# A change to a kernel

A Trainium2 kernel in raw Bass. Each change is traced through the code before it is run; then its result is given, and at the end why.

## The inputs

From the reference program:

~~~python
kernel_name = 'mk_recurrent_d1_jaxref_r8_d548a4'
~~~

The reference program's inputs, by name, type and shape:

~~~text
L0_attn_X: float32 [4, 1024, 128]
L0_attn_Wq: float32 [128, 1024]
L0_attn_Wk: float32 [128, 1024]
L0_attn_Wv: float32 [128, 1024]
L0_attn_Wpost: float32 [1024, 128]
L0_ffn_weight: float32 [128, 128]
L0_ffn_bias: float32 [128]
~~~

## The kernel

This version passes the check below. Parts that the changes do not touch are left out, as marked.

~~~python
from contextlib import ExitStack
import concourse.bass as bass
from concourse import mybir
def gated_attention_kernel(nc, x, wq, wk, wv, wpost, ffn_w, ffn_b, ident_in, neg_eye_in, out):
    F32, F32R = mybir.dt.float32, mybir.dt.float32r
    ALU, ACT, AX = mybir.AluOpType, mybir.ActivationFunctionType, mybir.AxisListType
    P = 128
    B, S, D = x.shape
    HD = wq.shape[1]
    DH = 64
    HP = HD // (2 * DH)
    NP = B * HP
    NT = B * S // P
    KT = S // P
    HALF = 512
    NS = 2 * NP
    QT = HALF // P
    NB = S // P
    QBK = 4
    LN_EPS, Q_EPS, Q_MAX, QB = 1e-5, 1e-30, 7.5, 32
    att_d = nc.dram_tensor("att_scratch", (NP, P, S), F32, kind="Internal").ap()
    x_t = x.rearrange("b (t p) d -> p (b t) d", p=P)
    out_t = out.rearrange("b (t p) d -> p (b t) d", p=P)
    def extras(s, r):
        n, half = s // 2, s % 2
        before, behind = [], []
        if half == 0:
            if n + 1 < NP and r < 2:
                before.append(("qk"[r], n + 1, 0))
                behind.append(("qk"[r], n + 1, 1))
            if r == 2 and n > 0:
                behind.append(("turn_x", n - 1))
            if r == 3 and n > 0:
                before.append(("ffn", n - 1))
        else:
            if n + 1 < NP and r == 0:
                before.append(("v", n + 1, 0))
                behind.append(("v", n + 1, 1))
            if r == 1 and n == 0:
                before.append(("w",))
            if r == 1 and n % HP in (4, 5) and n // HP + 1 < B:
                behind.append(("x", n // HP + 1, n % HP - 4))
        if r == 2 - half and s > 0:
            before.append(("den", s - 1))
        if r == 2 and half == 1:
            before.append(("quant", n))
        if r == 3 and s + 1 < NS:
            behind.append(("turn", s + 1))
        return before, behind
    FILLS = [("v", 0, 0), ("v", 0, 1), ("turn", 0)]
    for s in range(NS):
        for r in range(4):
            for part in extras(s, r):
                FILLS += part
    FILLS += [("den", NS - 1), ("turn_x", NP - 1), ("ffn", NP - 1)]
    number = {use: i for i, use in enumerate(FILLS)}
    fill_number = {use: i for i, use in enumerate(u for u in FILLS if u[0] != "quant")}
    own = [slice(0, DH), slice(DH, P)]
    halves = (slice(0, HALF), slice(HALF, S))
    with ExitStack() as ctx:
        sb = lambda n, s, d=F32: ctx.enter_context(nc.sbuf_tensor(n, s, d))
        sem = lambda n: ctx.enter_context(nc.semaphore(n))
        w_q, w_k, w_v = (sb(f"w_{n}", [P, HD]) for n in "qkv")
        xT = [sb(f"xTs{b}", [P, S]) for b in range(B)]
        with ExitStack() as rounded:
            sbr = lambda n, s: rounded.enter_context(nc.sbuf_tensor(n, s, F32R))
# ... lines 67 to 69 left out
        q_hi_back, q_lo_back, k_hi_back = ([sb(f"{n}_back{z}", [P, S]) for z in (0, 1)] for n in ("q_hi", "q_lo", "k_hi"))
# ... lines 71 to 73 left out
        vals = [sb(f"vals{z}", [P, KT, P]) for z in (0, 1)]
# ... lines 75 to 79 left out
        half_maxes = sb("half_maxes", [P, 2, QT, 2])
# ... lines 81 to 91 left out
        quant = [sb(f"quant{z}", [P, D]) for z in (0, 1)]
# ... lines 93 to 95 left out
        ffn_wT = sb("ffn_wT", [P, D])
        quant_T = sb("quant_T", [P, D])
# ... lines 98 to 107 left out
        TC = HALF // P
        NC = NT // TC
        scores = [ctx.enter_context(nc.psum_tensor(f"scores{u}", [P, 2, HALF], F32)) for u in (0, 1)]
        acc = ctx.enter_context(nc.psum_tensor("acc", [P, HALF], F32))
        peaks = ctx.enter_context(nc.psum_tensor("peaks", [P, 2, HALF], F32))
        extra = ctx.enter_context(nc.psum_tensor("extra", [P, HALF], F32))
# ... lines 114 to 126 left out
        post_done, post_read, res_step, result_done, written = (sem(k) for k in ("post_done", "post_read", "res_step", "result_done", "written"))
        consts_set = sem("consts_set")
        first_filled = sem("first_filled")
        extra_filled, extra_read = sem("extra_filled"), sem("extra_read")
        peaks_filled, peaks_read = sem("peaks_filled"), sem("peaks_read")
        maxima_ready = sem("maxima_ready")
        highs_ready, lows_ready = sem("highs_ready"), sem("lows_ready")
        scores_ready, probs_ready, probs_summed = sem("scores_ready"), sem("probs_ready"), sem("probs_summed")
# ... lines 135 to 138 left out
        N_SET = 5
        first = {("x", 0, 0): scores[0][:, 0, :], ("q", 0, 0): acc[:, :], ("k", 0, 0): extra[:, :],
                 ("x", 0, 1): scores[0][:, 1, :], ("q", 0, 1): scores[1][:, 0, :], ("k", 0, 1): scores[1][:, 1, :]}
        FIRST = list(first)
        FIRST_PEAKS = (0, 2, 4, 6, 1, 3, 5, 7)
        parts = [(0, 0, NB // 2), (0, NB // 2, NB // 2)] + [(b, 0, NB) for b in range(1, B)]
        def part_of(b, k):
            return k if b == 0 else b + 1
        def high_number(use):
            name, n, half = use
            return 4 * n + 1 + ("qk".index(name) + 2 * half if n == 0 else 2 * "qk".index(name) + half)
        def above(eng, s, value):
            if value > 0:
                eng.wait_ge(s, value)
        def is_filled(eng, use):
            if use in first:
                eng.wait_ge(first_filled, FIRST.index(use) + 1)
            else:
                eng.wait_ge(extra_filled, fill_number[use] + 1)
        def bank(use):
            return first.get(use, extra[:, :])
        def is_read(eng, use):
            eng.wait_ge(extra_read, number[use] + 1)
        @block.sync
        def _(sp):
            def load_x(b):
                sp.dma_start(x_in[:, :, :], x[b].rearrange("(t p) d -> p t d", p=P)).then_inc(x_loaded, 16)
# ... lines 166 to 176 left out
            def load_next_x(b):
                sp.wait_ge(xn_ready, 2 * b)
                load_x(b)
            def store_att(s):
                p, cols = s // 2, halves[s % 2]
                sp.wait_ge(normalised, s + 1)
                sp.dma_start(att_d[p, :, cols], att[p % HP][:, cols]).then_inc(stored[p % HP], 16)
            def load_att(p):
                sp.dma_start(home[p], att_d[p, :, :]).then_inc(att_loaded[p], 16)
            def load_x_back(c):
                sp.dma_start(x_back[c].rearrange("p (t d) -> p t d", d=D), x_t[:, c * TC:(c + 1) * TC, :]).then_inc(x_loaded_back[c], 16)
# ... lines 188 to 199 left out
            sp.dma_start(wp, wpost.rearrange("(h p) d -> p h d", p=P)).then_inc(wp_loaded, 16)
            sp.wait_ge(scores_ready, KT * (NS - 2))
            sp.wait_ge(pv_done, KT * (NS - 2))
            for p in range(HP, HP + 5):
                load_att(p)
            sp.wait_ge(scores_ready, KT * NS)
            for c in (0, 1):
                load_x_back(c)
            for p in range(HP + 5, 2 * HP):
                load_att(p)
            sp.wait_ge(pv_done, KT * NS)
            sp.wait_ge(probs_summed, (KT - 1) * NS)
            for p in range(2 * HP, 3 * HP):
                load_att(p)
            for c in (2, 3):
                load_x_back(c)
            sp.wait_ge(normalised, NS)
            for c in range(4, NC):
                load_x_back(c)
# ... lines 219 to 223 left out
        def _(pe):
# ... lines 225 to 227 left out
            def fill(use):
                if use in first:
                    return first[use], first_filled
                above(pe, extra_read, number[use])
                return extra[:, :], extra_filled
            def has_xT(b, half):
                if b == 0:
                    pe.wait_ge(xT_ready, half + 1)
                else:
                    is_read(pe, ("x", b, 1))
            def project(use):
                name, n, half = use
                z, at = n % 2, (n % HP) * P
                w, filled = fill(use)
                pe.wait_ge(w_loaded if n > 0 else w0_loaded, 48)
                has_xT(n // HP, half)
                weights = w_q if name == "q" else w_k
                for h in (0, 1):
                    last = mm(w[own[h], :], weights[:, at + h * DH:at + (h + 1) * DH], xT[n // HP][:, halves[half]],
                              start=True, stop=True, tile_position=col[h])
                last.then_inc(filled, 1)
            def project_v(use):
                _, n, half = use
                at = (n % HP) * P
                w, filled = fill(use)
                pe.wait_ge(w_loaded if n > 0 else w0_loaded, 48)
                has_xT(n // HP, 1)
                for t in range(QT):
                    for h in (0, 1):
                        tokens = half * HALF + t * P + h * DH
                        last = mm(w[own[h], t * P:(t + 1) * P], xT[n // HP][:, tokens:tokens + DH], w_v[:, at:at + P],
                                  start=True, stop=True, tile_position=col[h])
                last.then_inc(filled, 1)
            def transpose_x(use):
                _, b, half = use
# ... lines 263 to 274 left out
            def turn(use):
                w, filled = fill(use)
                pe.wait_ge(maxima_ready, use[1] + 1)
                for h in (0, 1):
                    last = mm(w[own[h], 0:P], maxes[:, h, :], ident[:, :], start=True, stop=True, tile_position=col[h])
                last.then_inc(filled, 1)
            def turn_square(use, src):
# ... lines 282 to 286 left out
                nc.tensor.transpose(w[:, 0:P], src, ident[:, :]).then_inc(filled, 1)
            def ffn(use):
                w, filled = fill(use)
                is_read(pe, ("turn_x", use[1]))
                mm(w[:, 0:D], quant_T[:, :], ffn_wT[:, :], start=True, stop=True).then_inc(filled, 1)
            def run(use):
                kind = use[0]
                if kind in ("q", "k"):
                    project(use)
                elif kind == "v":
                    project_v(use)
                elif kind == "x":
                    transpose_x(use)
                elif kind == "den":
                    sums(use)
                elif kind == "turn":
                    turn(use)
                elif kind == "turn_x":
                    turn_square(use, quant[use[1] % 2][:, :])
                elif kind == "quant":
                    pass
                elif kind == "w":
                    turn_square(use, ffn_wq[:, :])
                else:
                    ffn(use)
            def peak(s, f):
                n, z = s // 2, (s // 2) % 2
                t, keys = (s % 2) * QT + f // 2, halves[f % 2]
                if s % 2 == 0 and f == 0:
                    pe.wait_ge(highs_ready, 4 * n + 4)
                above(pe, peaks_read, 8 * s + f)
                for h in (0, 1):
                    last = mm(peaks[:, h, :], q_hi[z][own[h], t * P:(t + 1) * P], k_hi[z][own[h], keys],
                              start=True, stop=True, tile_position=row[h])
                last.then_inc(peaks_filled, 1)
            def score(s, j):
                z, qs, ks = (s // 2) % 2, halves[s % 2], slice(j * P, (j + 1) * P)
                if j == 0 and s == 0:
                    pe.wait_ge(peaks_read, 8)
                if j == 0 and s < 2:
                    pe.wait_ge(lows_ready, 4)
                elif j == 0:
                    is_read(pe, ("k", s // 2, 1))
                above(pe, probs_ready, 8 * s + j - 1)
                w = scores[j % 2]
                for left, right, begins in ((k_hi, q_hi, True), (k_hi, q_lo, False), (k_lo, q_hi, False)):
                    for h in (0, 1):
                        mm(w[:, h, :], left[z][own[h], ks], right[z][own[h], qs], start=begins, stop=False, tile_position=row[h])
                if j == 0:
                    is_read(pe, ("turn", s))
                for h in (0, 1):
                    last = mm(w[:, h, :], ones_r[own[h], :], max_rows[s % 2][own[h], :], start=False, stop=True, tile_position=row[h])
                last.then_inc(scores_ready, 1)
            def weigh(s, j):
                if j == 0:
                    above(pe, acc_read, s)
                    is_read(pe, ("v", s // 2, 1))
                pe.wait_ge(probs_ready, 8 * s + j + 1)
                for h in (0, 1):
                    last = mm(acc[own[h], :], vals[(s // 2) % 2][:, j, own[h]], probs[j][:, h, :],
                              start=(j == 0), stop=(j == KT - 1), tile_position=col[h])
                last.then_inc(pv_done, 1)
            def first_peak(i):
                f = FIRST_PEAKS[i]
                keys = halves[f % 2]
                pe.wait_ge(highs_ready, 2 if f % 2 == 0 else 4)
                above(pe, peaks_read, i - 1)
                for h in (0, 1):
                    last = mm((peaks if i % 2 == 0 else scores[0])[:, h, :], q_hi[0][own[h], f // 2 * P:(f // 2 + 1) * P],
                              k_hi[0][own[h], keys], start=True, stop=True, tile_position=row[h])
                last.then_inc(peaks_filled, 1)
            pe.wait_ge(ident_loaded, 16)
            transpose_x(("x", 0, 0))
# ... lines 360 to 365 left out
            for i in range(1, 6):
                first_peak(i)
            pe.wait_ge(lows_ready, 4)
            project_v(("v", 0, 0))
            first_peak(6)
            project_v(("v", 0, 1))
            first_peak(7)
            pe.wait_ge(consts_set, N_SET)
            turn(("turn", 0))
            for s in range(NS):
                for r in range(4):
                    before, behind = extras(s, r)
                    if s + 1 < NS:
                        peak(s + 1, 2 * r)
                    score(s, 2 * r)
                    score(s, 2 * r + 1)
                    if s + 1 < NS:
                        peak(s + 1, 2 * r + 1)
                    for use in before:
                        run(use)
                    if r > 0:
                        weigh(s, 2 * r - 2)
                        weigh(s, 2 * r - 1)
                    elif s > 0:
                        weigh(s - 1, 6)
                        weigh(s - 1, 7)
                    for use in behind:
                        run(use)
            weigh(NS - 1, 6)
            weigh(NS - 1, 7)
            def post(p, half):
                b, h = p // HP, p % HP
                for t in range(TC):
                    for i in (0, 1):
                        tokens = half * HALF + t * P + i * DH
                        last = mm(scores[b % 2][own[i], half, t * D:(t + 1) * D], home[p][:, tokens:tokens + DH], wp[:, h, :],
                                  start=(h == 0 and t == 0), stop=(h == HP - 1 and t == TC - 1), tile_position=col[i])
                if h == HP - 1:
                    last.then_inc(post_done, 1)
            pe.wait_ge(wp_loaded, 16)
            pe.wait_ge(probs_ready, KT * NS)
            for p in range(HP):
                pe.wait_ge(gelu_done, p + 1)
# ... lines 409 to 419 left out
        def _(act):
            sa = nc.scalar
            def negate_means(p):
                b, t0, nt = parts[p]
                act.wait_ge(summed, p + 1)
                sa.activation(stats[:, 5, b, t0:t0 + nt], stats[:, 0, b, t0:t0 + nt], ACT.Copy, scale=-1.0 / D).then_inc(means_ready, 1)
            def centre(p):
                b, t0, nt = parts[p]
                act.wait_ge(means_ready, p + 1)
                for t in range(t0, t0 + nt):
                    last = sa.activation(x_in[:, t, :], x_in[:, t, :], ACT.Identity, bias=stats[:, 5, b, t:t + 1])
                last.then_inc(centred, 1)
            def square(p):
                b, t0, nt = parts[p]
                act.wait_ge(centred, p + 1)
                sa.activation(squares[:, t0:t0 + nt, :], x_in[:, t0:t0 + nt, :], ACT.Square).then_inc(squared, 1)
            def root(p):
                b, t0, nt = parts[p]
                act.wait_ge(var_summed, p + 1)
                var = stats[:, 1, b, t0:t0 + nt]
                sa.activation(var, var, ACT.Identity, scale=1.0 / D, bias=eps[:, :]).then_inc(var_ready, 1)
                act.wait_ge(var_ready, p + 1)
                sa.activation(stats[:, 2, b, t0:t0 + nt], var, ACT.Sqrt).then_inc(root_ready, 1)
            def scale_rows(b, part):
                act.wait_ge(refined, 4 * part_of(b, 0) + 4)
                for t in range(4 * part, 4 * part + 4):
                    last = sa.activation(xn[b][:, t, :], x_in[:, t, :], ACT.Copy, scale=stats[:, 3, b, t:t + 1])
                last.then_inc(xn_ready, 1)
            def unscale(t):
                act.wait_ge(block_inverses, t // NB + 1)
                act.wait_ge(extra_read, number["quant", t])
                for c in range(QBK):
                    last = sa.activation(extra[:, 2 * P + c * QB:2 * P + (c + 1) * QB], xn[t // NB][:, t % NB, c * QB:(c + 1) * QB],
                                         ACT.Copy, scale=blk_inv[:, t, c:c + 1])
                last.then_inc(unscaled, 1)
            def gates(b):
                for t in range(b * NB, (b + 1) * NB):
                    is_read(act, ("ffn", t))
                sa.activation(gate[:, b * NB:(b + 1) * NB, :], gate[:, b * NB:(b + 1) * NB, :], ACT.Silu).then_inc(gated, 1)
            def gelu(p):
                if p < NP - HP:
                    act.wait_ge(att_loaded[p], 16)
                else:
                    act.wait_ge(normalised, 2 * p + 2)
                sa.activation(home[p], home[p], ACT.Gelu).then_inc(gelu_done, 1)
            def copy_xT(use):
                _, b, half = use
                is_filled(act, use)
                sa.copy(xT[b][:, halves[half]], bank(use)).then_inc(xT_ready, 1)
            def copy_xT_later(use):
                _, b, half = use
                is_filled(act, use)
                sa.copy(xT[b][:, halves[half]], bank(use)).then_inc(extra_read, 1)
            def high(use):
                name, n, half = use
                is_filled(act, use)
                dst = (q_hi if name == "q" else k_hi)[n % 2]
                sa.copy(dst[:, halves[half]], bank(use)).then_inc(highs_ready, 1)
            def copy_v(use):
                _, n, half = use
                is_filled(act, use)
                sa.copy(vals[n % 2][:, half * QT:(half + 1) * QT, :].rearrange("p t e -> p (t e)"), bank(use)).then_inc(extra_read, 1)
            def copy_sums(s):
                above(act, normalised, s - 1)
                is_filled(act, ("den", s))
                sa.copy(inv[s % 2][:, :], extra[:, :]).then_inc(extra_read, 1)
            def copy_square(use, dst):
                is_filled(act, use)
                sa.copy(dst[:, :], extra[:, 0:P]).then_inc(extra_read, 1)
            def copy_acc(s):
                act.wait_ge(pv_done, 8 * s + 8)
                above(act, normalised, s - 1)
                sa.copy(raw[s % 2][:, :], acc[:, :]).then_inc(acc_read, 1)
            def exps(s, j):
                act.wait_ge(scores_ready, 8 * s + j + 1)
                if s > 0:
                    act.wait_ge(pv_done, 8 * (s - 1) + j + 1)
                    act.wait_ge(probs_summed, 7 * (s - 1) + max(1, j))
                sa.activation(probs[j][:, :, :], scores[j % 2][:, :, :], ACT.Exp, scale=DH ** -0.5).then_inc(probs_ready, 1)
            act.wait_ge(consts_set, N_SET)
            sa.activation(spare[:, :], eps[:, :], ACT.Sqrt)
# ... lines 501 to 511 left out
            for s in range(NS):
                n, half = s // 2, s % 2
                ahead = n + 1 < NP
                later = n // HP + 1
                for r in range(4):
                    exps(s, 2 * r)
                    exps(s, 2 * r + 1)
                    if r == 0:
                        if ahead and half == 0:
                            high(("q", n + 1, 0))
                        if ahead and half == 1:
                            copy_v(("v", n + 1, 0))
                        if s > 0:
                            copy_acc(s - 1)
                        if ahead and half == 0:
                            high(("q", n + 1, 1))
                        if ahead and half == 1:
                            copy_v(("v", n + 1, 1))
                    if r == 1:
                        if ahead and half == 0:
                            high(("k", n + 1, 0))
                            high(("k", n + 1, 1))
                        if half == 1 and n == 0:
                            copy_square(("w",), ffn_wT)
                        if half == 1:
                            copy_sums(s - 1)
                        if half == 1 and n % HP in (4, 5) and later < B:
                            copy_xT_later(("x", later, n % HP - 4))
                    if r == 2:
                        if s > 0 and half == 0:
                            copy_sums(s - 1)
                        if half == 0 and n > 0:
                            copy_square(("turn_x", n - 1), quant_T)
                    if half == 1 and r == 1:
                        unscale(n)
                    if half == 0 and r == 3 and n % HP == 1 and n > 1:
                        gates(n // HP - 1)
                    if later < B:
                        if half == 0 and r == 3 and n % HP == 2:
                            negate_means(part_of(later, 0))
                            centre(part_of(later, 0))
                        if half == 1 and r == 2 and n % HP == 2:
                            square(part_of(later, 0))
                        if half == 0 and r == 3 and n % HP == 3:
                            root(part_of(later, 0))
                        if half == 1 and r > 1 and n % HP == 3:
                            scale_rows(later, r - 2)
            copy_acc(NS - 1)
            for p in range(HP):
                gelu(p)
# ... lines 562 to 569 left out
        def _(pool):
            gp = nc.gpsimd
            gp.memset(ones[:, :], 1.0).then_inc(consts_set, 1)
            gp.memset(ones_r[:, :].bitcast(F32), 1.0).then_inc(consts_set, 1)
            gp.memset(maxes[:, :, :], 0.0).then_inc(consts_set, 1)
            gp.memset(exponent[:, :].bitcast(mybir.dt.int32), 0x7F800000).then_inc(consts_set, 1)
            gp.memset(eps[:, :], LN_EPS).then_inc(consts_set, 1)
            def normalise(s):
                pool.wait_ge(inverted, 4 * s + 4)
                pool.wait_ge(acc_read, s + 1)
                p = s // 2
                above(pool, stored[p % HP], 32 * (p // HP))
                gp.tensor_tensor(att[p % HP][:, halves[s % 2]], raw[s % 2][:, :], inv[s % 2][:, :], ALU.mult).then_inc(normalised, 1)
            def refine(p):
                b, t0, nt = parts[p]
                var, r, t = (stats[:, k, b, t0:t0 + nt] for k in (1, 3, 4))
                pool.wait_ge(inverse_ready, p + 1)
                gp.tensor_tensor(t, r, r, ALU.mult).then_inc(refined, 1)
                pool.wait_ge(refined, 4 * p + 1)
                gp.tensor_tensor(t, t, var, ALU.mult).then_inc(refined, 1)
                pool.wait_ge(refined, 4 * p + 2)
                gp.tensor_scalar(t, t, -0.5, 1.5, ALU.mult, ALU.add).then_inc(refined, 1)
                pool.wait_ge(refined, 4 * p + 3)
                gp.tensor_tensor(r, r, t, ALU.mult).then_inc(refined, 1)
            def floor_blocks(b):
                blocks = blk_max[:, b * NB:(b + 1) * NB, :]
                pool.wait_ge(block_maxima, b + 1)
                gp.tensor_scalar(blocks, blocks, 1.0 / Q_MAX, Q_EPS, ALU.mult, ALU.max).then_inc(block_scales, 1)
            refine(0)
            refine(1)
            for s in range(NS):
                later = s // 2 // HP + 1
                for j in range(1, KT):
                    if s == 0 and j == 7:
                        floor_blocks(0)
                    if later < B and s % 2 == 1:
                        if s // 2 % HP == 3 and j == 5:
                            refine(part_of(later, 0))
                        if s // 2 % HP == 4 and j == 7:
                            floor_blocks(later)
                    pool.wait_ge(probs_ready, 8 * s + j + 1)
                    if j == 1 and s > 1:
                        is_filled(pool, ("den", s - 2))
                    if j > 1:
                        pool.wait_ge(probs_summed, 7 * s + j - 1)
                    before = probs[0] if j == 1 else prob_sum[s % 2]
                    gp.tensor_tensor(prob_sum[s % 2][:, :, :], before[:, :, :], probs[j][:, :, :], ALU.add).then_inc(probs_summed, 1)
                    if j == 5 and s > 1:
                        normalise(s - 2)
            normalise(NS - 2)
            normalise(NS - 1)
        @block.vector
        def _(dve):
            v = nc.vector
            def sum_rows(p):
                b, t0, nt = parts[p]
                if b == 0:
                    dve.wait_ge(x0_loaded[p], 16)
                else:
                    dve.wait_ge(x_loaded, 16 * b)
                v.tensor_reduce(stats[:, 0, b, t0:t0 + nt], x_in[:, t0:t0 + nt, :], AX.X, ALU.add).then_inc(summed, 1)
            def sum_squares(p):
                b, t0, nt = parts[p]
                dve.wait_ge(squared, p + 1)
                v.tensor_reduce(stats[:, 1, b, t0:t0 + nt], squares[:, t0:t0 + nt, :], AX.X, ALU.add).then_inc(var_summed, 1)
            def invert_root(p):
                b, t0, nt = parts[p]
                dve.wait_ge(root_ready, p + 1)
                v.reciprocal(stats[:, 3, b, t0:t0 + nt], stats[:, 2, b, t0:t0 + nt]).then_inc(inverse_ready, 1)
            def centre_first(p):
                _, t0, nt = parts[p]
                rows = x_in[:, t0:t0 + nt, :]
                dve.wait_ge(means_ready, p + 1)
                v.tensor_tensor(rows, rows, stats[:, 5, 0, t0:t0 + nt].unsqueeze(2).broadcast_to([P, nt, D]), ALU.add).then_inc(centred, 1)
# ... lines 644 to 648 left out
            def block_max(b):
                dve.wait_ge(xn_ready, 2 * b + 2)
                v.tensor_reduce(blk_max[:, b * NB:(b + 1) * NB, :].rearrange("p t c -> p (t c)"),
                                xn[b][:, :, :].rearrange("p t (c q) -> p (t c) q", q=QB), AX.X, ALU.max,
                                apply_absolute_value=True).then_inc(block_maxima, 1)
            def block_inverse(b):
                ts = slice(b * NB, (b + 1) * NB)
                dve.wait_ge(block_scales, b + 1)
                v.reciprocal(blk_inv[:, ts, :], blk_max[:, ts, :]).then_inc(block_inverses, 1)
            n_blocks = [0]
            def block_step(ins):
                n_blocks[0] += 1
                ins.then_inc(blocks_step, 1)
                dve.wait_ge(blocks_step, n_blocks[0])
# ... lines 663 to 668 left out
            def quantise(before, part, src, dst, q, g, tile, done_sem):
# ... lines 670 to 673 left out
                def step(ins):
                    ins.then_inc(quant_step, 1)
                    done[0] = done[0] + 1
                    dve.wait_ge(quant_step, done[0])
                h, f = (t[:, :] for t in tmp)
                BIG = 1.5 * 2.0 ** 24
# ... lines 680 to 686 left out
                else:
# ... lines 688 to 690 left out
                    step(v.scalar_tensor_tensor(g, q, -2.0, f, ALU.mult, ALU.add))
                    v.tensor_tensor(blocked(dst), blocked(g), spread(blk_max), ALU.mult).then_inc(done_sem, 1)
            def quantise_tile(t, part):
                if part == 0:
                    dve.wait_ge(unscaled, t + 1)
                quantise(9 + 8 * t, part, None, quant[t % 2][:, :], extra[:, 2 * P:3 * P], extra[:, 3 * P:4 * P],
                         t, extra_read)
            def gate_argument(t):
                is_filled(dve, ("ffn", t))
                v.tensor_tensor(gate[:, t, :], extra[:, 0:D], bias[:, :], ALU.add).then_inc(extra_read, 1)
            def low(use):
                name, n, half = use
                z, cols = n % 2, halves[half]
                dve.wait_ge(highs_ready, high_number(use))
                hi, lo = (q_hi, q_lo) if name == "q" else (k_hi, k_lo)
                v.tensor_tensor(lo[z][:, cols], bank(use), hi[z][:, cols], ALU.subtract
                                ).then_inc(lows_ready if use in first else extra_read, 1)
            def reduce_peaks(s, f):
                dve.wait_ge(peaks_filled, 8 * s + f + 1)
                v.tensor_reduce(half_maxes[:, :, f // 2, f % 2], peaks[:, :, :], AX.X, ALU.max).then_inc(peaks_read, 1)
            def join_maxima(s):
                dve.wait_ge(peaks_read, 8 * s + 8)
                v.tensor_reduce(maxes[:, :, 0:QT], half_maxes[:, :, :, :], AX.X, ALU.max).then_inc(maxima_ready, 1)
            def spread_rows(s):
                is_filled(dve, ("turn", s))
                v.tensor_tensor(max_rows[s % 2][:, :].rearrange("r (k p) -> r k p", k=QT),
                                extra[:, 0:P].unsqueeze(1).broadcast_to([P, QT, P]),
                                neg_eye[:, :].unsqueeze(2).broadcast_to([P, QT, P]), ALU.mult).then_inc(extra_read, 1)
            def invert(s, c):
                if c == 0:
                    is_read(dve, ("den", s))
                cols = slice(c * P, (c + 1) * P)
                v.reciprocal(inv[s % 2][:, cols], inv[s % 2][:, cols]).then_inc(inverted, 1)
            def first_reduce(i):
                f = FIRST_PEAKS[i]
                dve.wait_ge(peaks_filled, i + 1)
                v.tensor_reduce(half_maxes[:, :, f // 2, f % 2], (peaks if i % 2 == 0 else scores[0])[:, :, :], AX.X, ALU.max
                                ).then_inc(peaks_read, 1)
            for p in (0, 1):
                sum_rows(p)
# ... lines 731 to 752 left out
            for s in range(NS):
                n, half = s // 2, s % 2
                next_step, ahead, later = s + 1 < NS, n + 1 < NP, n // HP + 1
                even = half == 0 and ahead
                for r in range(4):
                    if next_step:
                        reduce_peaks(s + 1, 2 * r)
                    if r == 1 and even:
                        low(("q", n + 1, 1))
                    if r == 2 and even:
                        low(("k", n + 1, 1))
                    if r < 2 and s > 1:
                        invert(s - 2, 2 * r)
                    if r > 1 and half == 1:
                        quantise_tile(n, r - 2)
                    if next_step:
                        reduce_peaks(s + 1, 2 * r + 1)
                    if r == 0 and even:
                        low(("q", n + 1, 0))
                    if r == 1 and even:
                        low(("k", n + 1, 0))
                    if r < 2 and s > 1:
                        invert(s - 2, 2 * r + 1)
                    if s == 0 and r == 3:
                        block_max(0)
                    if s == 1 and r == 0:
                        block_inverse(0)
                    if later < B:
                        if half == 0 and r == 3 and n % HP == 2:
                            sum_rows(part_of(later, 0))
                        if half == 1 and r == 3 and n % HP == 2:
                            sum_squares(part_of(later, 0))
                        if half == 1 and r == 0 and n % HP == 3:
                            invert_root(part_of(later, 0))
                        if half == 0 and r == 3 and n % HP == 4:
                            block_max(later)
                        if half == 0 and r == 3 and n % HP == 5:
                            block_inverse(later)
                    if r == 3 and half == 0 and n > 0:
                        gate_argument(n - 1)
                    if r == 3 and next_step:
                        join_maxima(s + 1)
                        spread_rows(s + 1)
            def result(c):
                b, half = c // 2, c % 2
                rows = xn[b][:, half * TC:(half + 1) * TC, :]
                as_rows = lambda a: a.rearrange("p (t d) -> p t d", d=D)
                dve.wait_ge(post_done, c + 1)
                v.tensor_tensor(rows, as_rows(scores[b % 2][:, half, :]), rows, ALU.add).then_inc(post_read, 1)
                dve.wait_ge(post_read, c + 1)
                dve.wait_ge(gated, b + 1)
                v.tensor_tensor(rows, rows, gate[:, c * TC:(c + 1) * TC, :], ALU.mult).then_inc(res_step, 1)
                dve.wait_ge(res_step, c + 1)
                dve.wait_ge(x_loaded_back[c], 16)
                v.tensor_tensor(rows, rows, as_rows(x_back[c]), ALU.add).then_inc(result_done, 1)
            for c in range(4):
                invert(NS - 2, c)
            for c in (0, 1):
                result(c)
# ... lines 812 to 816 left out
_INS = ["L0_attn_X", "L0_attn_Wq", "L0_attn_Wk", "L0_attn_Wv", "L0_attn_Wpost", "L0_ffn_weight", "L0_ffn_bias"]
def kernel(**inputs):
# ... lines 819 to 823 left out
    def add(name, a):
        arrays[name] = a
        args.append(nc.dram_tensor(name, a.shape, mybir.dt.from_np(a.dtype), kind="ExternalInput").ap())
# ... lines 827 to 829 left out
    add("neg_identity", -np.tile(np.eye(64, 4, dtype=np.float32), (2, 1)))
    out = nc.dram_tensor("out_dram", inputs["L0_attn_X"].shape, mybir.dt.float32, kind="ExternalOutput").ap()
# ... lines 832 to 835 left out
~~~

## The check

Each version is built for the chip and then run in the instruction-level simulator with its race detector on. The run must end, and the outputs must be finite and agree with the reference within bounds. A version can fail by a data race, a semaphore race, a deadlock, NaN or inf, wrong values, a read of memory that it has not written, or a refusal by the build. The simulator fills memory that was never written with NaN and refuses most reads of bytes that still belong to an earlier tile.

## Change 1, to the kernel above

~~~diff
--- before.py
+++ after.py
@@ -24,37 +24,46 @@
     def extras(s, r):
         n, half = s // 2, s % 2
         before, behind = [], []
+        if r == 0:
+            if s > 0:
+                before.append(("den", s - 1))
+            if half == 1:
+                before.append(("quant", n))
+            elif n > 0:
+                behind.append(("turn_x", n - 1))
+        else:
+            if half == 0 and n > 0:
+                before.append(("ffn", n - 1))
+            if s + 1 < NS:
+                behind.append(("turn", s + 1))
+        return before, behind
+    def lent(s, r):
+        n, half = s // 2, s % 2
         if half == 0:
-            if n + 1 < NP and r < 2:
-                before.append(("qk"[r], n + 1, 0))
-                behind.append(("qk"[r], n + 1, 1))
-            if r == 2 and n > 0:
-                behind.append(("turn_x", n - 1))
-            if r == 3 and n > 0:
-                before.append(("ffn", n - 1))
-        else:
-            if n + 1 < NP and r == 0:
-                before.append(("v", n + 1, 0))
-                behind.append(("v", n + 1, 1))
-            if r == 1 and n == 0:
-                before.append(("w",))
-            if r == 1 and n % HP in (4, 5) and n // HP + 1 < B:
-                behind.append(("x", n // HP + 1, n % HP - 4))
-        if r == 2 - half and s > 0:
-            before.append(("den", s - 1))
-        if r == 2 and half == 1:
-            before.append(("quant", n))
-        if r == 3 and s + 1 < NS:
-            behind.append(("turn", s + 1))
-        return before, behind
+            return [("qk"[r], n + 1, 0), ("qk"[r], n + 1, 1)] if n + 1 < NP else []
+        if r == 0:
+            return [("v", n + 1, 0), ("v", n + 1, 1)] if n + 1 < NP else []
+        if n == 0:
+            return [("w",)]
+        if n % HP == 4 and n // HP + 1 < B:
+            return [("x", n // HP + 1, 0), ("x", n // HP + 1, 1)]
+        return []
     FILLS = [("v", 0, 0), ("v", 0, 1), ("turn", 0)]
+    LENT = []
     for s in range(NS):
-        for r in range(4):
+        for r in (0, 1):
             for part in extras(s, r):
                 FILLS += part
+            LENT += lent(s, r)
     FILLS += [("den", NS - 1), ("turn_x", NP - 1), ("ffn", NP - 1)]
     number = {use: i for i, use in enumerate(FILLS)}
     fill_number = {use: i for i, use in enumerate(u for u in FILLS if u[0] != "quant")}
+    lent_number = {use: i for i, use in enumerate(LENT)}
+    lent_place = {use: i for s in range(NS) for r in (0, 1) for i, use in enumerate(lent(s, r))}
+    lent_up_to = [0]
+    for s in range(NS):
+        for r in (0, 1):
+            lent_up_to.append(lent_up_to[-1] + len(lent(s, r)))
     own = [slice(0, DH), slice(DH, P)]
     halves = (slice(0, HALF), slice(HALF, S))
     with ExitStack() as ctx:
@@ -127,6 +136,7 @@
         post_done, post_read, res_step, result_done, written = (sem(k) for k in ("post_done", "post_read", "res_step", "result_done", "written"))
         consts_set = sem("consts_set")
         first_filled = sem("first_filled")
+        lent_filled, lent_read = sem("lent_filled"), sem("lent_read")
         extra_filled, extra_read = sem("extra_filled"), sem("extra_read")
         peaks_filled, peaks_read = sem("peaks_filled"), sem("peaks_read")
         maxima_ready = sem("maxima_ready")
@@ -153,12 +163,21 @@
         def is_filled(eng, use):
             if use in first:
                 eng.wait_ge(first_filled, FIRST.index(use) + 1)
+            elif use in lent_number:
+                eng.wait_ge(lent_filled, lent_number[use] + 1)
             else:
                 eng.wait_ge(extra_filled, fill_number[use] + 1)
         def bank(use):
+            if use in lent_place:
+                return scores[1][:, lent_place[use], :]
             return first.get(use, extra[:, :])
         def is_read(eng, use):
-            eng.wait_ge(extra_read, number[use] + 1)
+            if use in lent_number:
+                eng.wait_ge(lent_read, lent_number[use] + 1)
+            else:
+                eng.wait_ge(extra_read, number[use] + 1)
+        def has_read(use):
+            return lent_read if use in lent_number else extra_read
         @block.sync
         def _(sp):
             def load_x(b):
@@ -228,6 +247,8 @@
             def fill(use):
                 if use in first:
                     return first[use], first_filled
+                if use in lent_number:
+                    return bank(use), lent_filled
                 above(pe, extra_read, number[use])
                 return extra[:, :], extra_filled
             def has_xT(b, half):
@@ -314,15 +335,25 @@
                 t, keys = (s % 2) * QT + f // 2, halves[f % 2]
                 if s % 2 == 0 and f == 0:
                     pe.wait_ge(highs_ready, 4 * n + 4)
-                above(pe, peaks_read, 8 * s + f)
+                place = scores[0] if f % 4 == 3 else peaks
+                if f % 4 == 3:
+                    pe.wait_ge(probs_ready, 8 * (s - 1) + f)
+                elif f % 4 == 0 and s > 1:
+                    pe.wait_ge(peaks_read, 8 * s + f - 1)
+                else:
+                    pe.wait_ge(peaks_read, 8 * s + f)
                 for h in (0, 1):
-                    last = mm(peaks[:, h, :], q_hi[z][own[h], t * P:(t + 1) * P], k_hi[z][own[h], keys],
+                    last = mm(place[:, h, :], q_hi[z][own[h], t * P:(t + 1) * P], k_hi[z][own[h], keys],
                               start=True, stop=True, tile_position=row[h])
                 last.then_inc(peaks_filled, 1)
             def score(s, j):
                 z, qs, ks = (s // 2) % 2, halves[s % 2], slice(j * P, (j + 1) * P)
-                if j == 0 and s == 0:
-                    pe.wait_ge(peaks_read, 8)
+                if j == 0:
+                    pe.wait_ge(peaks_read, 8 * s + 8)
+                if j == 4 and s + 1 < NS:
+                    pe.wait_ge(peaks_read, 8 * s + 12)
+                if j % 4 == 1:
+                    above(pe, lent_read, lent_up_to[2 * s + j // 4])
                 if j == 0 and s < 2:
                     pe.wait_ge(lows_ready, 4)
                 elif j == 0:
@@ -373,24 +404,32 @@
             pe.wait_ge(consts_set, N_SET)
             turn(("turn", 0))
             for s in range(NS):
-                for r in range(4):
+                for r in (0, 1):
                     before, behind = extras(s, r)
-                    if s + 1 < NS:
-                        peak(s + 1, 2 * r)
-                    score(s, 2 * r)
-                    score(s, 2 * r + 1)
-                    if s + 1 < NS:
-                        peak(s + 1, 2 * r + 1)
+                    peaks_here = (lambda f: peak(s + 1, 4 * r + f)) if s + 1 < NS else (lambda f: None)
+                    late = [(s, j) for j in range(4)] if r == 1 else [(s - 1, j) for j in range(4, 8)] if s > 0 else []
+                    peaks_here(0)
+                    score(s, 4 * r)
+                    score(s, 4 * r + 1)
+                    peaks_here(1)
+                    score(s, 4 * r + 2)
+                    score(s, 4 * r + 3)
+                    peaks_here(2)
+                    peaks_here(3)
                     for use in before:
                         run(use)
-                    if r > 0:
-                        weigh(s, 2 * r - 2)
-                        weigh(s, 2 * r - 1)
-                    elif s > 0:
-                        weigh(s - 1, 6)
-                        weigh(s - 1, 7)
+                    for at in late[:2]:
+                        weigh(*at)
+                    if lent(s, r):
+                        pe.wait_ge(probs_ready, 8 * s + 4 * r + 4)
+                    for use in lent(s, r):
+                        run(use)
+                    for at in late[2:]:
+                        weigh(*at)
                     for use in behind:
                         run(use)
+            weigh(NS - 1, 4)
+            weigh(NS - 1, 5)
             weigh(NS - 1, 6)
             weigh(NS - 1, 7)
             def post(p, half):
@@ -469,7 +508,7 @@
             def copy_xT_later(use):
                 _, b, half = use
                 is_filled(act, use)
-                sa.copy(xT[b][:, halves[half]], bank(use)).then_inc(extra_read, 1)
+                sa.copy(xT[b][:, halves[half]], bank(use)).then_inc(lent_read, 1)
             def high(use):
                 name, n, half = use
                 is_filled(act, use)
@@ -478,14 +517,14 @@
             def copy_v(use):
                 _, n, half = use
                 is_filled(act, use)
-                sa.copy(vals[n % 2][:, half * QT:(half + 1) * QT, :].rearrange("p t e -> p (t e)"), bank(use)).then_inc(extra_read, 1)
+                sa.copy(vals[n % 2][:, half * QT:(half + 1) * QT, :].rearrange("p t e -> p (t e)"), bank(use)).then_inc(has_read(use), 1)
             def copy_sums(s):
                 above(act, normalised, s - 1)
                 is_filled(act, ("den", s))
                 sa.copy(inv[s % 2][:, :], extra[:, :]).then_inc(extra_read, 1)
             def copy_square(use, dst):
                 is_filled(act, use)
-                sa.copy(dst[:, :], extra[:, 0:P]).then_inc(extra_read, 1)
+                sa.copy(dst[:, :], bank(use)[:, 0:P]).then_inc(has_read(use), 1)
             def copy_acc(s):
                 act.wait_ge(pv_done, 8 * s + 8)
                 above(act, normalised, s - 1)
@@ -513,49 +552,42 @@
                 n, half = s // 2, s % 2
                 ahead = n + 1 < NP
                 later = n // HP + 1
-                for r in range(4):
-                    exps(s, 2 * r)
-                    exps(s, 2 * r + 1)
-                    if r == 0:
-                        if ahead and half == 0:
-                            high(("q", n + 1, 0))
-                        if ahead and half == 1:
-                            copy_v(("v", n + 1, 0))
-                        if s > 0:
-                            copy_acc(s - 1)
-                        if ahead and half == 0:
-                            high(("q", n + 1, 1))
-                        if ahead and half == 1:
-                            copy_v(("v", n + 1, 1))
-                    if r == 1:
-                        if ahead and half == 0:
-                            high(("k", n + 1, 0))
-                            high(("k", n + 1, 1))
-                        if half == 1 and n == 0:
-                            copy_square(("w",), ffn_wT)
-                        if half == 1:
-                            copy_sums(s - 1)
-                        if half == 1 and n % HP in (4, 5) and later < B:
-                            copy_xT_later(("x", later, n % HP - 4))
-                    if r == 2:
-                        if s > 0 and half == 0:
-                            copy_sums(s - 1)
-                        if half == 0 and n > 0:
-                            copy_square(("turn_x", n - 1), quant_T)
-                    if half == 1 and r == 1:
+                for r in (0, 1):
+                    for j in range(4 * r, 4 * r + 4):
+                        exps(s, j)
+                    if r == 0 and s > 0:
+                        copy_sums(s - 1)
+                    if r == 0 and half == 1:
                         unscale(n)
-                    if half == 0 and r == 3 and n % HP == 1 and n > 1:
+                    if half == 0 and ahead:
+                        high(("qk"[r], n + 1, 0))
+                        high(("qk"[r], n + 1, 1))
+                    if half == 1 and r == 0 and ahead:
+                        copy_v(("v", n + 1, 0))
+                        copy_v(("v", n + 1, 1))
+                    if half == 1 and r == 1 and n == 0:
+                        copy_square(("w",), ffn_wT)
+                    if half == 1 and r == 1 and n % HP == 4 and later < B:
+                        copy_xT_later(("x", later, 0))
+                        copy_xT_later(("x", later, 1))
+                    if r == 0 and s > 0:
+                        copy_acc(s - 1)
+                    if r == 0 and half == 0 and n > 0:
+                        copy_square(("turn_x", n - 1), quant_T)
+                    if half == 0 and r == 1 and n % HP == 1 and n > 1:
                         gates(n // HP - 1)
                     if later < B:
-                        if half == 0 and r == 3 and n % HP == 2:
+                        if half == 0 and r == 1 and n % HP == 2:
                             negate_means(part_of(later, 0))
                             centre(part_of(later, 0))
-                        if half == 1 and r == 2 and n % HP == 2:
+                        if half == 1 and r == 1 and n % HP == 2:
                             square(part_of(later, 0))
-                        if half == 0 and r == 3 and n % HP == 3:
+                        if half == 0 and r == 1 and n % HP == 3:
                             root(part_of(later, 0))
-                        if half == 1 and r > 1 and n % HP == 3:
-                            scale_rows(later, r - 2)
+                        if half == 1 and r == 1 and n % HP == 3:
+                            scale_rows(later, 0)
+                        if half == 0 and r == 0 and n % HP == 4:
+                            scale_rows(later, 1)
             copy_acc(NS - 1)
             for p in range(HP):
                 gelu(p)
@@ -600,7 +632,7 @@
             for s in range(NS):
                 later = s // 2 // HP + 1
                 for j in range(1, KT):
-                    if s == 0 and j == 7:
+                    if s == 0 and j == 4:
                         floor_blocks(0)
                     if later < B and s % 2 == 1:
                         if s // 2 % HP == 3 and j == 5:
@@ -704,10 +736,10 @@
                 dve.wait_ge(highs_ready, high_number(use))
                 hi, lo = (q_hi, q_lo) if name == "q" else (k_hi, k_lo)
                 v.tensor_tensor(lo[z][:, cols], bank(use), hi[z][:, cols], ALU.subtract
-                                ).then_inc(lows_ready if use in first else extra_read, 1)
+                                ).then_inc(lows_ready if use in first else lent_read, 1)
             def reduce_peaks(s, f):
                 dve.wait_ge(peaks_filled, 8 * s + f + 1)
-                v.tensor_reduce(half_maxes[:, :, f // 2, f % 2], peaks[:, :, :], AX.X, ALU.max).then_inc(peaks_read, 1)
+                v.tensor_reduce(half_maxes[:, :, f // 2, f % 2], (scores[0] if f % 4 == 3 else peaks)[:, :, :], AX.X, ALU.max).then_inc(peaks_read, 1)
             def join_maxima(s):
                 dve.wait_ge(peaks_read, 8 * s + 8)
                 v.tensor_reduce(maxes[:, :, 0:QT], half_maxes[:, :, :, :], AX.X, ALU.max).then_inc(maxima_ready, 1)
@@ -753,46 +785,44 @@
             for s in range(NS):
                 n, half = s // 2, s % 2
                 next_step, ahead, later = s + 1 < NS, n + 1 < NP, n // HP + 1
-                even = half == 0 and ahead
-                for r in range(4):
+                for r in (0, 1):
+                    for f in (4 * r, 4 * r + 1):
+                        if next_step:
+                            reduce_peaks(s + 1, f)
+                        if r == 0 and s > 1:
+                            invert(s - 2, 2 + f)
+                        if r == 1 and s > 0:
+                            invert(s - 1, f - 4)
                     if next_step:
-                        reduce_peaks(s + 1, 2 * r)
-                    if r == 1 and even:
-                        low(("q", n + 1, 1))
-                    if r == 2 and even:
-                        low(("k", n + 1, 1))
-                    if r < 2 and s > 1:
-                        invert(s - 2, 2 * r)
-                    if r > 1 and half == 1:
-                        quantise_tile(n, r - 2)
-                    if next_step:
-                        reduce_peaks(s + 1, 2 * r + 1)
-                    if r == 0 and even:
-                        low(("q", n + 1, 0))
-                    if r == 1 and even:
-                        low(("k", n + 1, 0))
-                    if r < 2 and s > 1:
-                        invert(s - 2, 2 * r + 1)
-                    if s == 0 and r == 3:
+                        reduce_peaks(s + 1, 4 * r + 2)
+                        reduce_peaks(s + 1, 4 * r + 3)
+                    if r == 1 and next_step:
+                        join_maxima(s + 1)
+                    if r == 1 and half == 0 and n > 0:
+                        gate_argument(n - 1)
+                    if half == 0 and ahead:
+                        low(("qk"[r], n + 1, 0))
+                        low(("qk"[r], n + 1, 1))
+                    if half == 1 and r == 0:
+                        quantise_tile(n, 0)
+                        quantise_tile(n, 1)
+                    if s == 0 and r == 0:
                         block_max(0)
-                    if s == 1 and r == 0:
+                    if s == 0 and r == 1:
                         block_inverse(0)
-                    if later < B:
-                        if half == 0 and r == 3 and n % HP == 2:
+                    if r == 1 and next_step:
+                        spread_rows(s + 1)
+                    if later < B and r == 0:
+                        if half == 1 and n % HP == 1:
                             sum_rows(part_of(later, 0))
-                        if half == 1 and r == 3 and n % HP == 2:
+                        if half == 0 and n % HP == 3:
                             sum_squares(part_of(later, 0))
-                        if half == 1 and r == 0 and n % HP == 3:
+                        if half == 1 and n % HP == 3:
                             invert_root(part_of(later, 0))
-                        if half == 0 and r == 3 and n % HP == 4:
+                        if half == 1 and n % HP == 4:
                             block_max(later)
-                        if half == 0 and r == 3 and n % HP == 5:
+                        if half == 1 and n % HP == 5:
                             block_inverse(later)
-                    if r == 3 and half == 0 and n > 0:
-                        gate_argument(n - 1)
-                    if r == 3 and next_step:
-                        join_maxima(s + 1)
-                        spread_rows(s + 1)
             def result(c):
                 b, half = c // 2, c % 2
                 rows = xn[b][:, half * TC:(half + 1) * TC, :]
@@ -805,7 +835,7 @@
                 dve.wait_ge(res_step, c + 1)
                 dve.wait_ge(x_loaded_back[c], 16)
                 v.tensor_tensor(rows, rows, as_rows(x_back[c]), ALU.add).then_inc(result_done, 1)
-            for c in range(4):
+            for c in (2, 3):
                 invert(NS - 2, c)
             for c in (0, 1):
                 result(c)
~~~

### Trace

1. Hunks in order.
- `extras` keeps den, quant, turn_x, ffn and turn in bank `extra`, over two rounds per s.
- `lent` puts q, k, v, w and later x into the two banks of `scores[1]`. `LENT`, `lent_number`, `lent_place` and `lent_up_to` count them.
- Semaphores `lent_filled` and `lent_read` are new. `is_filled`, `bank`, `is_read`, `has_read` and `fill` route to them.
- `peak` and `reduce_peaks` use `scores[0]` for f % 4 == 3. `score` gets waits at j = 0, 4, 1 and 5.
- The PE, ACT and DVE loops are regrouped by four. The tail gains weigh 4 and 5, the pool's `floor_blocks(0)` moves to j == 4, and the tail inverts shrink to c = 2, 3.

2. `scores[0]`. In round r at step s the PE writes score 4r, score 4r+2, then peak f = 4r+3 of s+1. That peak waits `probs_ready, 8 * (s - 1) + f` with its own s one higher, so 8s+4r+3, which is exp 4r+2 finished. Does the next score wait for the reduce? Reduce f of step s+1 brings `peaks_read` to 8(s+1)+f+1. For f=3 this is 8s+12, the wait at j == 4. For f=7 it is 8(s+1)+8, the wait at j == 0 of the next step. At s=0 the value is 8, from the first peaks. At the last step j == 4 is guarded and no peak was written. Closed.

3. Bank pair `peaks`. f=4 follows f=2, whose reduce gives 8s+3 = 8s+f-1. f=0 follows f=6 of the step before, reduce count 8(s-1)+7 = 8s-1. Both match the `s > 1` branch. For s=1, f=0 waits 8, covering every first peak. f=1 and f=2 wait 8s+f, each the reduce before it. Peak 3 has no `peaks_read` wait, but writes only `scores[0]`. Closed.

4. `scores[1]`, into the loan. `pe.wait_ge(probs_ready, 8 * s + 4 * r + 4)` means exp 4r+3 has read it. Out of the loan: `lent_up_to[2s + j//4]` at j=1 counts all loans through (s-1,1), and at j=5 through (s,0). At s=0, j=1 it is 0; j=5 gives 2. At s=1: j=1 gives 4, j=5 gives 6. At s=2, j=1 it is 7 with w. Each loan group has at most two members, placed 0 and 1, so they fill separate banks. ACT may read one while the PE fills the other or DVE reads the other. The Trainium skill's PSUM page ("PSUM bank collisions") makes a collision a matter of bank × quadrant. `low` of a bank waits `highs_ready` for the same bank, so ACT and DVE do not meet there.

5. Can `lent_read` be met by a wrong increment? DVE increments for q and k, ACT for v, w and x. Between groups the PE passes score j=1 or j=5, which needs the full prior count, before it fills the next group. Inside a group one engine increments in order. `high_number` for n>0 gives q0, q1, k0, k1, the ACT order. Closed.

6. `extra`. The order is v00, v01, turn0, turn1, then den0, quant0, turn2, then den1, turn_x0, ffn0, turn3. Each fill waits `extra_read` at its number. `unscale` waits number["quant", n], so den(s-1) is out, and turn(s+1) waits one more, so the quantise is finished. ACT issues copy_sums before unscale, matching. In even steps turn_x follows den and its copy follows copy_sums. No cycle. The last step gives den 62, quant 31, then the tail uses.

7. Does ffn(0) still see `ffn_wT`, now that w counts on `lent_read`? Score(2,1) waits 7, which includes w, and ffn(0) comes later on the PE. Closed. `quant_T` is rewritten only after turn_x fills, behind the previous ffn on the PE, which completes in order by the skill's TensorE page.

8. q, k and v buffers. Loans for pair n+1 come at s=2n (q, k) and s=2n+1, r=0 (v). Scores of pair n-1 ended at s=2n-1, and weigh(2n-1, 7) ran at s=2n, r=0. The ACT copies wait `lent_filled`, posted after those matmuls in PE order. `lo` is written after `highs_ready`. Readers wait `is_read` of ("k", n, 1) and ("v", n, 1), or highs 4n+4 for peaks. Closed.

9. Weigh and acc. weigh(s,0..3) run at (s,1), weigh(s,4..7) at (s+1,0). exps(s+1,0..3) need the former and exps(s+1,4..7) the latter, so both are issued in time. copy_acc(s-1) waits pv_done 8s, reached by late[2:] of (s,0), after the loans. ACT has copied q or v by then and nothing there waits on copy_acc. weigh(s,0) then waits acc_read s. The tail runs weigh 4 to 7. Closed.

10. Inversion. invert(s-1,0..1) at (s,1), then (s-1,2..3) at (s+1,0); counts run 4 per step. At s=1, r=1 it starts with invert(0,0). After the loop invert(NS-2,2..3) remain, as written. Pool normalise(s-2) at s, j=5 needs 4(s-2)+4, reached in DVE (s,0). copy_sums(s-1) needs normalised s-2, from pool step s-1. No loop forms.

11. Possible deadlock at the start: unscale(0) at (1,0) needs block_inverse(0), DVE (0,1), which needs floor_blocks(0), before pool j=4. That needs block_max(0), DVE (0,0), and xn_ready 2. The pool has needed only exps 0..3. Closed.

12. Layer norm of the next batch: sum_rows s=3; negate and centre s=4, r=1; square s=5, r=1; sum_squares s=6, r=0; root s=6, r=1; invert_root s=7, r=0; refine pool s=7, j=5; scale_rows s=7, r=1 and s=8, r=0; block_max s=9, r=0; x loan s=9, r=1; floor_blocks s=9, j=7; block_inverse s=11, r=0. Each producer precedes its waiter, and no producer waits for its consumer's step. xT[1] is first used for pair 8, at n=7, through `is_read` of the lent x.

13. DVE at (s,1): reduces, join, gate_argument, lows of k, spread. PE issues ffn, weigh, k loans, weigh, turn. Same order, with turn waiting `maxima_ready` that join has given. `max_rows[(s+1)%2]` was last read by score(s-1,7), before the turn fill. At (s,0), DVE quantises after reduces 0..3, which free score(s,4). Closed.

14. SP: the `home` loads from p = HP on wait scores_ready and pv_done, which still mean the same scores and weighs. Loaded buffers of pair NP-2 are not touched by the loans for NP-1. post writes `scores` after probs_ready KT*NS, with no peaks or loans left outstanding. SP lines and the bodies of sums, transpose_x, turn_square and quantise that are omitted are not judged.

15. Operands: a matmul targets PSUM; ACT and DVE read PSUM, the pool none. `bank(use)[:, 0:P]` slices an AP, as `w[own[h], :]` does already. No memory grows, and two semaphores are added.

16. Weighing: no fault was found. The riskiest access is the loan of `scores[1]` between exp 4r+3 and score 4r+5, closed by `above(pe, lent_read, lent_up_to[2 * s + j // 4])` and the probs_ready wait. The peak in `scores[0]` is closed by the j == 0 and j == 4 waits. What remains is the omitted lines, so the forecast is a pass.

Verdict before the run: it passes the check (chance of passing: 84 in 100).

### Result

The version passed the check. It also gave the right result on a Trainium2 chip.

## Why change 1 passed

A near version deadlocked:

~~~text
DeadlockException: Deadlock detected!
simulate(): machine quiescent with 17 timeline(s) still parked — deadlock:
  core 0 I-11110: parked on SemWait { wait: SyncWait { sync_type: semaphore, id: 120, ant_name: Some("block_inverses"), wait_mode: sem_ge_imm, wait_value: Some(1), wait_reg: None }, receive_overhead_ns: 4 }
  core 0 I-14356: parked on SemWait { wait: SyncWait { sync_type: semaphore, id: 178, ant_name: Some("probs_ready"), wait_mode: sem_ge_imm, wait_value: Some(13), wait_reg: None }, receive_overhead_ns: 8 }
[cut]
~~~

From that version to this one:

~~~diff
--- before.py
+++ after.py
@@ -633,5 +633,5 @@
                 later = s // 2 // HP + 1
                 for j in range(1, KT):
-                    if s == 0 and j == 7:
+                    if s == 0 and j == 4:
                         floor_blocks(0)
                     if later < B and s % 2 == 1:
@@ -809,5 +809,5 @@
                     if s == 0 and r == 0:
                         block_max(0)
-                    if s == 1 and r == 0:
+                    if s == 0 and r == 1:
                         block_inverse(0)
                     if r == 1 and next_step:
~~~

The easiest place to break was the first batch's block scales. `unscale(0)` now runs on ACT at s = 1, r = 0, where it waits `block_inverses` for 1. DVE runs `quantise_tile(0, 0)` in the same round, and that waits `unscaled` for 1.

The near version issued `block_inverse(0)` under `s == 1 and r == 0`, behind that quantise in DVE program order. ACT waited for the reciprocal, and DVE waited for ACT before issuing it. The message shows this: one timeline parked on `block_inverses` at 1. The wait on `probs_ready` at 13 is likely the pool's add at s = 1, j = 4 (8 + 4 + 1), because ACT had stopped after exps 0 to 3, at 12.

`if s == 0 and r == 1:` puts the reciprocal one round ahead of the quantise. By the code, `floor_blocks(0)` at j == 7 needs only exps 0 to 6 before it. DVE at (0, 1) already needs exp 7 through the k loans, so the move to j == 4 is not what breaks the cycle. That single edit was not run.

The rule comes from the code: an engine's program order must place a producer ahead of any wait whose fulfilment depends on it. In the kernel before the change, `block_inverse(0)` at (1, 0) preceded `quantise_tile` at r = 2, and `unscale` ran at r = 1.

The trace in hindsight. The forecast was right. Step 11 decided it: it followed `block_inverses` from `unscale(0)` at (1, 0) back to DVE (0, 1), then to the pool before j = 4 (exps 0 to 3) and `block_max(0)` at (0, 0). It did not name `quantise_tile(0, 0)` as the DVE wait that makes this placement necessary, and step 16 ranked the `scores[1]` loan as riskier. Step 14 leans on the placement of `home`, whose lines are left out. The pass settles in the simulator the doubts about omitted bodies that step 16 left open, and the chip run gave the right result.

To carry over. When work on several in-order engines is regrouped into fewer rounds, check for each first-trip producer that it is issued ahead of every wait on its own engine that depends on it through another engine, as `block_inverse(0)` is ahead of `quantise_tile(0, 0)`.
